# A change to a kernel

A Trainium2 kernel in Tile. Each change is traced through the code before it is run; then its result is given, and at the end why.

## The kernel

This version passes the check below. Parts that the changes do not touch are left out, as marked.

~~~python
from contextlib import ExitStack
import concourse.bass as bass
import concourse.tile as tile
from concourse import mybir
from concourse.masks import make_identity
from concourse._compat import with_exitstack
FP = mybir.dt.float32
BF = mybir.dt.bfloat16
HF = mybir.dt.float16
I32 = mybir.dt.int32
AF = mybir.ActivationFunctionType
ALU = mybir.AluOpType
PE = mybir.EngineType.PE
DVE = mybir.EngineType.DVE
SP = mybir.EngineType.SP
PSUM = bass.MemoryType.PSUM
DRAM = bass.MemoryType.DRAM
MC = 96
RW = 128
BIG = float(1 << 22)
PADV = 200.0
FMAX = 3.4028234663852886e38
DONE = mybir.DependencyInfo(mybir.DependencyClass.Sync, mybir.DependencyReason.DATA)
WHY = "index below its bound by construction"
@with_exitstack
def gnn(ctx, tc, xr, xT, sdt, dfl, eat, wm12, bm12, bme, wme, wnet, wo1, wo2, bo1,
        ew1, eb1, ew2, eb2, nw1, nb1, nw2, nb2, out, parts=None, lead=0):
    nc = tc.nc
    N = out.shape[0]
    NB = xr.shape[0] // 128
    NC = NB + 1
    NT = sdt.shape[0]
    NSTEP = NT + NB - 1
    NSP = -(-NSTEP // 16) * 16
    NG = -(-NSP // 128)
# ... lines 36 to 38 left out
    const = ctx.enter_context(tc.tile_pool(name="const", bufs=1))
    dram = ctx.enter_context(tc.tile_pool(name="dram", bufs=1, space=DRAM))
    idf = const.tile([128, 128], FP)
    make_identity(nc, idf)
    idb = const.tile([128, 128], BF)
    nc.vector.tensor_copy(idb, idf)
    iof = const.tile([128, 128], FP)
    nc.gpsimd.iota(iof, [[1, 128]], base=0, channel_multiplier=0,
                   allow_small_or_imprecise_dtypes=True)
    iop = const.tile([128, 1], FP)
    nc.gpsimd.iota(iop, [[0, 1]], base=0, channel_multiplier=1,
                   allow_small_or_imprecise_dtypes=True)
    iob = const.tile([128, 128], BF)
    nc.vector.tensor_copy(iob, iof)
    ones = const.tile([128, 128], FP)
    nc.vector.memset(ones, 1.0)
    dlT = const.tile([128, NSP], FP)
    gix = const.tile([128, NSP], I32)
    jrow = const.tile([1, NSP], I32)
    eps = const.tile([128, 1], FP)
    nc.vector.memset(eps, 1e-5)
    first = ExitStack()
    l0 = first.enter_context(tc.tile_pool(name="l0", bufs=1))
    upto = ExitStack()
    l0d = upto.enter_context(tc.tile_pool(name="l0d", bufs=1, side="right"))
    trm = l0d.tile([128, 128], BF)
# ... lines 65 to 67 left out
    tri = l0d.tile([128, 128], FP)
    nc.vector.tensor_scalar(tri, trm, 1.0, None, op0=ALU.add)
    ioh = l0d.tile([128, 128, 16], BF)
    nc.vector.tensor_copy(ioh, iob.unsqueeze(2).to_broadcast([128, 128, 16]))
    iol = l0d.tile([128, NC, 16], BF)
    nc.vector.tensor_copy(iol, iob[:, :NC].unsqueeze(2).to_broadcast([128, NC, 16]))
    hib = l0d.tile([128, NSP], BF)
    lob = l0d.tile([128, NSP], BF)
    posA = l0d.tile([128, NSP], I32)
    msg1 = l0.tile([128, NB, 3, MC], BF)
    msg2 = l0d.tile([128, NB, 3, MC], BF)
    m1f = msg1.rearrange("p b h c -> p (b h c)")
    m2f = msg2.rearrange("p b h c -> p (b h c)")
    wea = l0d.tile([128, MC], BF)
    wnet_s = l0.tile([97, MC], FP)
    nc.sync.dma_start(wnet_s, wnet)
    d_hi = dram.tile([NSP, 128], BF, name="d_hi")
    d_dl = dram.tile([NSP, 128], BF, name="d_dl")
    d_ea = dram.tile([NSP, 3, 16 * 128], BF, name="d_ea")
    d_we = dram.tile([3, 16, MC], BF, name="d_we")
    d_j = dram.tile([NG, 128], I32, name="d_j")
    d_A = dram.tile([NB * 128, 128], FP, name="d_A")
    d_b = dram.tile([3, 2 * MC], BF, name="d_b")
    d_e = dram.tile([3, 128], BF, name="d_e")
    d_c = dram.tile([NB, 3, 128], BF, name="d_c")
    def split3(eng, out3, x, scr):
        nc.scalar.copy(out3(0), x)
        eng.tensor_tensor(scr, x, out3(0), ALU.subtract)
        nc.scalar.copy(out3(1), scr)
        eng.tensor_tensor(out3(2), scr, out3(1), ALU.subtract)
    K = len(parts)
    pinfo = []
    for pi, (s0, s1) in enumerate(parts):
        s1e = min(s1, NSTEP)
        NS = -(-(min(NT, s1e - s0) + NB) // 4) * 4
        low = NT - s0 if s1e == NSTEP else max(0, s1e - NB - s0 + 1)
        d_X = dram.tile([(NS + 1) * 128, RW], FP, name=f"d_X{pi}")
        d_G = dram.tile([NS * 128, RW], FP, name=f"d_G{pi}")
        C0 = l0d.tile([128, NC], FP, name=f"C0_{pi}")
        endc = const.tile([128, NB], I32, name=f"endc{pi}")
        bsr = l0.tile([1, NS], I32, name=f"bsr{pi}")
        pinfo.append((s0, s1, s1e, NS, low, d_X, d_G, C0, endc, bsr))
    fills = [[] for _ in parts]
    def hots(pool, u):
        oh = pool.tile([128, 128, 16], BF, name="ohh")
        nc.vector.tensor_tensor(
            oh, ioh, hib[:, u:u + 16].unsqueeze(1).to_broadcast([128, 128, 16]), ALU.is_equal)
        ol = pool.tile([128, NC, 16], BF, name="ohl")
        nc.vector.tensor_tensor(
            ol, iol, lob[:, u:u + 16].unsqueeze(1).to_broadcast([128, NC, 16]), ALU.is_equal)
        return oh, ol
    def prep(pi, p1, p2, ps, fill):
        s0, s1, s1e, NS, low, d_X, d_G, C0, endc, bsr = pinfo[pi]
        for t0 in range(low, NS + 1, 16):
            k = min(16, NS + 1 - t0)
# ... lines 123 to 127 left out
        hp = ps.tile([128, NC], FP, name="hp", bufs=1)
# ... lines 129 to 134 left out
        cnt = p1.tile([128, NC], FP, name="q_cnt")
        nc.vector.tensor_copy(cnt, hp)
        pr = ps.tile([128, 2, NC], FP, name="pr", bufs=1)
        nc.tensor.matmul(pr[:, 0, :], ones, cnt, start=True, stop=True)
        nc.tensor.matmul(pr[:, 1, :], tri, cnt, start=True, stop=True)
        tot = p1.tile([128, NB], FP, name="q_tot")
        nc.vector.tensor_copy(tot, pr[:, 0, :NB])
        tbi = p1.tile([128, NB], I32, name="q_tbi")
        nc.vector.tensor_copy(tbi, tot)
        nc.vector.tensor_scalar(tbi, tbi, 7, None, op0=ALU.arith_shift_right)
        tb = p1.tile([128, NB], FP, name="q_tb")
        nc.vector.tensor_scalar(tb, tbi, 1.0, None, op0=ALU.add)
        ts = p1.tile([128, NB], FP, name="q_ts")
        nc.vector.tensor_tensor_scan(ts, ones[:, :NB], tb, 0.0, op0=ALU.mult, op1=ALU.add)
        nc.vector.tensor_tensor(ts, ts, tb, ALU.subtract)
        ebf = p1.tile([1, NB], FP, name="q_ebf")
        nc.vector.scalar_tensor_tensor(ebf, ts[0:1], 128.0, tot[0:1], op0=ALU.mult, op1=ALU.add)
        pf = ps.tile([NB, 1], FP, name="sm")
        nc.tensor.matmul(pf, ebf, ones[0:1, 0:1], start=True, stop=True)
        fix = p1.tile([NB, 8], I32, name="q_fix")
        nc.vector.tensor_scalar(fix, iof[:NB, :8], 16.0, pf, op0=ALU.mult, op1=ALU.add)
        for i in range(8):
# ... lines 157 to 161 left out
            for o in fills[pi][:len(fills[pi]) - i]:
                tc.add_manual_dep(f.ins, o.ins.name, DONE, reason="the rest is filled first")
# ... lines 164 to 168 left out
        en = p1.tile([128, NB], FP, name="q_en")
        nc.vector.scalar_tensor_tensor(en, C0[:, :NB], -1.0, cnt[:, :NB],
                                       op0=ALU.add, op1=ALU.add)
        emp = p1.tile([128, NB], FP, name="q_emp")
        nc.vector.tensor_scalar(emp, cnt[:, :NB], 0.0, BIG, op0=ALU.is_equal, op1=ALU.mult)
        nc.vector.tensor_tensor(endc, en, emp, ALU.max)
        pb = ps.tile([NB, 1], FP, name="sm")
        nc.tensor.matmul(pb, ts[0:1], ones[0:1, 0:1], start=True, stop=True)
        tsc = p1.tile([NB, 1], FP, name="q_tsc")
        nc.vector.tensor_copy(tsc, pb)
        iot = p1.tile([NB, NS], FP, name="q_iot")
        nc.gpsimd.iota(iot, [[1, NS]], base=0, channel_multiplier=0,
                       allow_small_or_imprecise_dtypes=True)
        cmp = p1.tile([NB, NS], FP, name="q_cmp")
        nc.vector.tensor_scalar(cmp, iot, tsc, None, op0=ALU.is_ge)
        for n0 in range(0, NS, 512):
            n = min(512, NS - n0)
            pq = ps.tile([1, 512], FP, name="sm")
# ... lines 187 to 191 left out
    q1 = q1s.enter_context(tc.tile_pool(name="q1", bufs=1))
    fill = q1.tile([128, 16 * RW], FP, name="fill")
    nc.vector.memset(fill, PADV)
    ng0 = min(NG, -(-parts[0][1] // 128))
    tix = [q1.tile([128, 1], I32, name=f"tix{g}") for g in range(NG)]
    j128 = [q1.tile([128, 1], FP, name=f"j128_{g}") for g in range(NG)]
    def steps(g, p2, ps):
        n = min(128, NSP - g * 128)
        r = slice(g * 128, g * 128 + n)
        sd = p2.tile([128, 256], I32, name="sd")
# ... lines 202 to 204 left out
        dl = p2.tile([128, 128], FP, name="dl")
        nc.vector.tensor_scalar(dl[:n], sd[:n, 128:], j128[g][:n], None, op0=ALU.subtract)
        va = p2.tile([128, 128], FP, name="va")
# ... lines 208 to 210 left out
        sv = p2.tile([128, 128], FP, name="sv")
        nc.vector.scalar_tensor_tensor(sv[:n], sd[:n, :128], float(-NB * 128), va[:n],
                                       op0=ALU.add, op1=ALU.mult)
        svi = p2.tile([128, 3, 128], I32, name="svi")
# ... lines 215 to 217 left out
        rw = p2.tile([128, 3, 128], BF, name="rw")
# ... lines 219 to 222 left out
        pt = ps.tile([128, 3, 128], BF, name="pt")
        for k in range(3):
            nc.tensor.transpose(pt[:, k, :n], rw[:n, k], idb[:n, :n])
        nc.scalar.copy(hib[:, r], pt[:, 0, :n])
        nc.scalar.copy(lob[:, r], pt[:, 1, :n])
        nc.scalar.copy(dlT[:, r], pt[:, 2, :n])
        gx = p2.tile([128, 128], FP, name="gx")
        nc.vector.scalar_tensor_tensor(gx[:, :n], lob[:, r], 128.0, hib[:, r],
                                       op0=ALU.mult, op1=ALU.add)
        nc.vector.tensor_scalar(gix[:, r], gx[:, :n], float(NB * 128 - 1), None, op0=ALU.min)
    def features(g, p1, eng):
        n = min(128, NSP - g * 128)
        ei = p1.tile([128, 16 * 128], FP, name="ei")
# ... lines 236 to 239 left out
        for c in range(0, 2048 + 3 * 256, 256):
            if c < 2048:
                if c % 512 == 0:
                    eh = p1.tile([128, 3, 512], BF, name="eh", bufs=3)
                q[c] = (eh[:n, :, c % 512:c % 512 + 256],
                        p1.tile([128, 256], FP, name="es", bufs=4)[:n], eh)
                nc.scalar.copy(q[c][0][:, 0], ei[:n, c:c + 256])
            a = c - 256
            if a in q:
                nc.vector.tensor_tensor(q[a][1], ei[:n, a:a + 256], q[a][0][:, 0], ALU.subtract)
            a -= 256
            if a in q:
                nc.scalar.copy(q[a][0][:, 1], q[a][1])
            a -= 256
            if a in q:
# ... lines 255 to 258 left out
    with ExitStack() as c2:
        p0 = c2.enter_context(tc.tile_pool(name="p0", bufs=1))
        fl = p0.tile([128, 2, NT], I32)
        ab = p0.tile([128, 2, NT], FP)
        ss = p0.tile([128, NT], FP)
        ww = p0.tile([128, NT], FP)
        scr = p0.tile([128, NT], FP)
        jcl = p0.tile([128, NG], I32)
        sidx = p0.tile([128, NG], FP)
        nc.gpsimd.iota(sidx, [[128, NG]], base=0, channel_multiplier=1,
                       allow_small_or_imprecise_dtypes=True)
        def where(c0, c1, gs):
# ... lines 271 to 288 left out
            for g in gs:
                tj = p0.tile([128, 2], FP, name="tj", bufs=2)
# ... lines 291 to 296 left out
                jc = p0.tile([128, 1], FP, name="jc", bufs=2)
# ... lines 298 to 301 left out
        p1 = c2.enter_context(tc.tile_pool(name="pa", bufs=1))
        p2 = c2.enter_context(tc.tile_pool(name="pb", bufs=2))
        ps = c2.enter_context(tc.tile_pool(name="ps_p", bufs=2, space=PSUM))
        for g in range(ng0):
            steps(g, p2, ps)
        def rest():
            we = p1.tile([16, MC], FP, name="we")
            nc.sync.dma_start(we, wme)
            weh = p1.tile([16, 3, MC], BF, name="weh")
            wes = p1.tile([16, MC], FP, name="wes")
# ... lines 312 to 315 left out
            wm_s = p1.tile([128, 2 * MC], FP, name="wm_s")
            nc.sync.dma_start(wm_s, wm12)
            bm_s = p1.tile([1, 2 * MC], FP, name="bm_s")
            nc.sync.dma_start(bm_s, bm12.unsqueeze(0))
            be_s = p1.tile([1, MC], FP, name="be_s")
            nc.sync.dma_start(be_s, bme.unsqueeze(0))
            nc.gpsimd.tensor_tensor(bm_s[:, :MC], bm_s[:, :MC], be_s, ALU.add)
            b3 = p1.tile([1, 3, 2 * MC], BF, name="b3")
            bs = p1.tile([1, 2 * MC], FP, name="bs")
            split3(nc.gpsimd, lambda i: b3[:, i], bm_s, bs)
            nc.sync.dma_start(d_b, b3)
            bm3 = p1.tile([3, 2 * MC], BF, name="bm3")
            nc.sync.dma_start(bm3, d_b)
            on3 = p1.tile([3, 128], BF, name="on3")
# ... lines 330 to 332 left out
            for b0 in range(0, NB, 4):
                nb = min(4, NB - b0)
                xt = p1.tile([128, 512], FP, name="xt", bufs=10)
                nc.sync.dma_start(xt[:, :nb * 128], xT[:, b0 * 128:(b0 + nb) * 128])
                xts.append(xt)
            for b0 in range(0, NB, 4):
                nb = min(4, NB - b0)
                xt = xts[b0 // 4]
                ms = p1.tile([128, 2, 4, MC], FP, name="ms", bufs=3)
                for k in range(0, nb, 2):
                    nk = min(2, nb - k)
                    pm = ps.tile([128, 2, 2 * MC], FP, name="pm")
# ... lines 345 to 348 left out
                    for t, m in ((1, msg2), (0, msg1)):
                        b = slice(b0 + k, b0 + k + nk)
                        x = pm[:, :nk, t * MC:(t + 1) * MC]
                        nc.scalar.copy(m[:, b, 0, :], x)
                        nc.vector.tensor_tensor(ms[:, t, k:k + nk], x, m[:, b, 0, :],
                                                ALU.subtract)
                yield
                for t, m in ((1, msg2), (0, msg1)):
                    b = slice(b0, b0 + nb)
                    nc.scalar.copy(m[:, b, 1, :], ms[:, t, :nb])
                    e = nc.vector if t else nc.gpsimd
                    e.tensor_tensor(m[:, b, 2, :], ms[:, t, :nb], m[:, b, 1, :], ALU.subtract)
# ... lines 361 to 371 left out
    def split_c(pool, C):
        hi = pool.tile([128, NC], BF, name="Chi")
        nc.vector.tensor_copy(hi, C)
        lo = pool.tile([128, NC], HF, name="Clo")
        nc.vector.tensor_tensor(lo, C, hi, ALU.subtract)
        return hi, lo
    def slots(pi, ld, oh, w, cw, hc, psn, psh):
        s0, s1, s1e, NS, low, d_X, d_G, C0, endc, bsr = pinfo[pi]
        n = -(-(s1e - s0) // 4)
        G = [dict() for _ in range(n)]
        rows, ohs = {}, {}
        def load(u):
            if u < s1e:
                nu = min(16, s1e - u)
                rows[u] = ld.tile([128, 16, 128], BF, name="hr")
                nc.sync.dma_start(rows[u][:, :nu], d_hi[u:u + nu].partition_broadcast(128))
        C = [None, None]
        load(s0)
        for i in range(-1, n + 2):
            if 0 <= i - 1 < n and (i - 1) % 2 == 0:
                Ca = C0
                if i > 1:
                    Ca = hc.tile([128, NC], FP, name="Ca")
                    nc.vector.tensor_tensor(Ca, C[0], C[1], ALU.add)
                C[:] = split_c(hc, Ca)
            g1 = G[i - 1] if 0 <= i - 1 < n else None
            g2 = G[i - 2] if 0 <= i - 2 < n else None
            if g1:
                nq = g1["nq"]
                sh = w.tile([128, 4, 128], BF, name="sh")
                nc.scalar.activation(sh[:, :nq], g1["ph"][:, :nq], AF.Relu)
                g1["sh"], g1["Ch"], g1["Cl"] = sh, C[0], []
            if g2:
                rk = w.tile([128, 4], FP, name="rk")
            for k in range(4):
                if g1 and k < g1["nq"]:
                    g1["Cl"].append(C[1])
                    Cn = cw.tile([128, NC], HF, name="Cn")
                    nc.vector.tensor_tensor(Cn, C[1], g1["pn"][:, k, :], ALU.add)
                    C[1] = Cn
                if g2 and k < g2["nq"]:
                    j2 = w.tile([128, NC], FP, name="j2")
                    nc.vector.scalar_tensor_tensor(
                        j2, g2["pg"][:, k, :], 1.0, g2["ohl"][:, :, g2["q"] + k], op0=ALU.mult,
                        op1=ALU.mult, accum_out=rk[:, k:k + 1])
            if g2:
                s = s0 + 4 * (i - 2)
                nc.scalar.copy(posA[:, s:s + g2["nq"]], rk[:, :g2["nq"]])
                g2.clear()
            if i + 1 < n:
                g = G[i + 1]
                s = s0 + 4 * (i + 1)
                q = (s - s0) % 16
                if q == 0:
                    load(s + 16)
                    ohs[s] = hots(oh, s)
                nq = min(4, s1e - s)
                hT = w.tile([128, 4, 128], BF, name="hT")
                nc.vector.tensor_scalar(hT[:, :nq], rows[s - q][:, q:q + nq], iop, None,
                                        op0=ALU.is_equal)
                g.update(q=q, nq=nq, hT=hT, ohh=ohs[s - q][0], ohl=ohs[s - q][1])
            if 0 <= i < n:
                g = G[i]
                ph = psh.tile([128, 4, 128], FP, name="ph")
                for k in range(g["nq"]):
                    nc.tensor.matmul(ph[:, k, :], g["hT"][:, k, :], g["hT"][:, k, :],
                                     start=True, stop=False)
                    nc.tensor.matmul(ph[:, k, :], idb, trm, start=False, stop=True)
                g["ph"] = ph
            if i >= 0 and (i < n or g1):
                sn = psn.tile([128, 2, 4, NC], FP, name="sn")
            if 0 <= i < n:
                for k in range(g["nq"]):
                    nc.tensor.matmul(sn[:, 0, k, :], g["ohh"][:, :, g["q"] + k],
                                     g["ohl"][:, :, g["q"] + k], start=True, stop=True)
                g["pn"] = sn[:, 0]
            if g1:
                for k in range(g1["nq"]):
                    nc.tensor.matmul(sn[:, 1, k, :], g1["hT"][:, k, :], g1["Ch"],
                                     start=True, stop=False)
                    nc.tensor.matmul(sn[:, 1, k, :], g1["hT"][:, k, :], g1["Cl"][k],
                                     start=False, stop=False)
                    nc.tensor.matmul(sn[:, 1, k, :], g1["sh"][:, k, :],
                                     g1["ohl"][:, :, g1["q"] + k], start=False, stop=True)
                g1["pg"] = sn[:, 1]
            yield s0 + 4 * max(0, i - 1)
    def d_phase(pi, ld, w, Rs, psp):
        s0, s1, s1e, NS, low, d_X, d_G, C0, endc, bsr = pinfo[pi]
        n = -(-(s1e - s0) // 4)
        G = [dict() for _ in range(n)]
        scs = []
        sup = {}
        def load(u):
            if u >= s1e:
                return
            nu = min(16, s1e - u)
            dr = ld.tile([128, 16, 128], BF, name="dr")
            nc.sync.dma_start(dr[:, :nu], d_dl[u:u + nu].partition_broadcast(128))
            ea = ld.tile([128, 16, 128], BF, name="ea")
            for h in range(0, 8, 3):
                nh = min(3, 8 - h)
                nc.sync.dma_start(
                    ea[16 * h:16 * (h + nh), :nu],
                    d_ea[u:u + nu, :nh].rearrange("s h (c e) -> (h c) s e", c=16))
            sup[u] = [dr, ea]
        load(s0)
        for i in range(-1, n + 1):
            if i >= 1:
                g = G[i - 1]
                s, nq = s0 + 4 * (i - 1), g["nq"]
                R = Rs[(i - 1) % len(Rs)]
                nc.scalar.copy(R[:, :nq, :MC], g["pp"][:, :nq, :])
                nc.scalar.copy(R[:, :nq, MC], hib[:, s:s + nq])
                for k in range(nq):
                    x = nc.gpsimd.indirect_dma_start(
                        out=d_X, out_offset=bass.IndirectOffsetOnAxis(
                            ap=posA[:, s + k:s + k + 1], axis=0),
                        in_=R[:, k, :], in_offset=None, bounds_check=NS * 128 - 1,
                        oob_is_err=False)
                    for o in scs[1:]:
                        tc.declare_no_dep(x.ins, o.ins, reason="slots are distinct")
                    for o in scs[:1] or fills[pi]:
                        tc.add_manual_dep(x.ins, o.ins.name, DONE,
                                          reason="slots are filled first")
                    scs.append(x)
                g.clear()
            if i + 1 < n:
                g = G[i + 1]
                s = s0 + 4 * (i + 1)
                q = (s - s0) % 16
                if q == 0:
                    load(s + 16)
                    _, jv = nc.values_load_multi_w_load_instructions(
                        jrow[0:1, s:min(s + 16, s1e)], engines=[PE], min_val=0, max_val=NB - 1,
                        skip_runtime_bounds_check_because=WHY)
                    sup[s].append(jv)
                nq = min(4, s1e - s)
                dr, ea, jv = sup[s - q]
                oT = w.tile([128, 4, 128], BF, name="oT")
                nc.vector.tensor_scalar(oT[:, :nq], dr[:, q:q + nq], iop, None, op0=ALU.is_equal)
                g.update(q=q, nq=nq, oT=oT, ea=ea, jv=jv)
            if 0 <= i < n:
                g = G[i]
                pp = psp.tile([128, 4, MC], FP, name="pp")
                for k in range(g["nq"]):
                    nc.tensor.matmul(pp[:, k, :], g["ea"][:, g["q"] + k, :], wea,
                                     start=True, stop=False)
                    for h in range(3):
                        nc.tensor.matmul(
                            pp[:, k, :], g["oT"][:, k, :],
                            m2f[:, bass.ds(g["jv"][g["q"] + k] * (3 * MC) + h * MC, MC)],
                            start=False, stop=(h == 2))
                g["pp"] = pp
            yield
    def s_phase(pi, cs, wx, w, wl, pss):
        s0, s1, s1e, NS, low, d_X, d_G, C0, endc, bsr = pinfo[pi]
        RTs, AGs, Lp, Sp = cs
        n = NS // 4
        G = [dict() for _ in range(n)]
        bv = None
        def load(i):
            if i < n:
                X = wx.tile([128, 4, RW], FP, name="X")
                nc.sync.dma_start(
                    X, d_X[i * 512:(i + 1) * 512].rearrange("(k p) c -> p k c", k=4))
                G[i]["X"] = X
        def at(i):
            return G[i] if 0 <= i < n else None
        for i in range(3):
            load(i)
        for i in range(-1, n + 9):
            load(i + 3)
            g = at(i - 1)
            if g:
                L = wl.tile([128, 513], BF, name="L", bufs=2)
                nc.scalar.copy(L[:, 1:], g["pl"].rearrange("p k e -> p (k e)"))
                nc.scalar.copy(L[:, 0:1], Lp)
                Lp = L[:, 512:513]
                g["L"] = L
            g = at(i - 3)
            if g:
                U = w.tile([128, 4, MC], FP, name="U")
                nc.vector.tensor_tensor(U, g["pE"], g["X"][:, :, :MC], ALU.add)
                g["U"] = U
            g = at(i - 5)
            if g:
                g["RT"] = RTs[i % 2]
                nc.scalar.activation(g["RT"][:MC, :], g["pU"].rearrange("p k e -> p (k e)"),
                                     AF.Relu)
            g = at(i + 1)
            if g:
                lb = w.tile([128, 4], BF, name="lb")
                nc.vector.tensor_copy(lb, g["X"][:, :, MC])
                g["lb"] = lb
            g = at(i - 7)
            if g:
                SC = w.tile([MC, 512], FP, name="SC")
                nc.vector.tensor_tensor_scan(SC, g["me"], g["pM"], Sp, op0=ALU.mult, op1=ALU.max)
                Sp = SC[:, 511:512]
                g["SC"] = SC
            g = at(i - 9)
            if g:
                AG = AGs[i % 2]
                nc.scalar.copy(AG[:, :, :MC], g["pT"])
                nc.scalar.dma_start(
                    d_G[(i - 9) * 512:(i - 8) * 512].rearrange("(k p) c -> p k c", k=4), AG)
                g.clear()
            g = at(i - 1)
            if g:
                L = g["L"]
                oS = w.tile([128, 4, 128], BF, name="oS")
                nc.vector.tensor_scalar(oS.rearrange("p k e -> p (k e)"), L[:, 1:], iop, None,
                                        op0=ALU.is_equal)
                me = wl.tile([MC, 512], BF, name="me")
                nc.vector.tensor_tensor(me, L[:MC, 1:], L[:MC, :512], ALU.is_equal)
                g["oS"], g["me"] = oS, me
            g = at(i)
            if g:
                pl = pss.tile([128, 4, 128], FP, name="pl")
                for k in range(4):
                    nc.tensor.matmul(pl[:, k, :], g["lb"][:, k:k + 1].to_broadcast([128, 128]),
                                     idb, start=True, stop=True)
                g["pl"] = pl
            g = at(i - 2)
            if g:
                if (i - 2) % 4 == 0:
                    t = (i - 2) * 4
                    _, bv = nc.values_load_multi_w_load_instructions(
                        bsr[0:1, t:min(t + 16, NS)], engines=[PE], min_val=0, max_val=NB - 1,
                        skip_runtime_bounds_check_because=WHY)
                pE = pss.tile([128, 4, MC], FP, name="pE")
                for k in range(4):
                    for h in range(3):
                        nc.tensor.matmul(
                            pE[:, k, :], g["oS"][:, k, :],
                            m1f[:, bass.ds(bv[(i - 2) % 4 * 4 + k] * (3 * MC) + h * MC, MC)],
                            start=(h == 0), stop=(h == 2))
                g["pE"] = pE
            g = at(i - 4)
            if g:
                pU = pss.tile([MC, 4, 128], FP, name="pU")
                for k in range(4):
                    nc.tensor.transpose(pU[:, k, :], g["U"][:, k, :], idf)
                g["pU"] = pU
            g = at(i - 6)
            if g:
                pM = pss.tile([MC, 512], FP, name="pM")
                nc.tensor.matmul(pM, wnet_s, g["RT"], start=True, stop=True)
                g["pM"] = pM
            g = at(i - 8)
            if g:
                pT = pss.tile([128, 4, 128], FP, name="pT")[:, :, :MC]
                for k in range(4):
                    nc.tensor.transpose(pT[:, k, :], g["SC"][:, k * 128:(k + 1) * 128],
                                        idf[:MC, :MC])
                g["pT"] = pT
            yield
    def end_rows(pi, b0, nb, a):
        NS, d_G, endc = pinfo[pi][3], pinfo[pi][6], pinfo[pi][8]
        for k in range(nb):
            nc.gpsimd.indirect_dma_start(
                out=a[:, k, :], out_offset=None, in_=d_G,
                in_offset=bass.IndirectOffsetOnAxis(ap=endc[:, b0 + k:b0 + k + 1], axis=0),
                bounds_check=NS * 128 - 1, oob_is_err=False)
    def ends(pi, w):
        if pi == 0:
            nc.gpsimd.memset(aggm, 0.0)
        for b0 in range(0, NB, 4):
            nb = min(4, NB - b0)
            if pi == 0:
                end_rows(pi, b0, nb, aggm[:, b0:b0 + nb, :])
            else:
                a = w.tile([128, 4, MC], FP, name="ea")[:, :nb]
                nc.gpsimd.memset(a, 0.0)
                end_rows(pi, b0, nb, a)
                nc.vector.tensor_tensor(aggm[:, b0:b0 + nb, :], aggm[:, b0:b0 + nb, :], a, ALU.max)
            yield
    def mix(main, *others):
        main, n = main
        others = [[g, k, 0] for g, k in others]
        i = 0
        for _ in main:
            i += 1
            for o in others:
                while o[2] < o[1] and o[2] * n < i * o[1]:
                    next(o[0], None)
                    o[2] += 1
        for o in others:
            while o[2] < o[1]:
                next(o[0], None)
                o[2] += 1
    def nd(pi):
        return -(-(pinfo[pi][2] - pinfo[pi][0]) // 4) + 2
    right = dict(side="right")
    c2 = upto
    if True:
        lr = c2.enter_context(tc.tile_pool(name="xr", bufs=2, **right))
        oh = c2.enter_context(tc.tile_pool(name="xo", bufs=2, **right))
        w = c2.enter_context(tc.tile_pool(name="xw", bufs=3, **right))
        cw = c2.enter_context(tc.tile_pool(name="xc", bufs=12, **right))
        hc = c2.enter_context(tc.tile_pool(name="xh", bufs=3, **right))
        rp = c2.enter_context(tc.tile_pool(name="xp", bufs=1, **right))
        psn = c2.enter_context(tc.tile_pool(name="xn", bufs=1, space=PSUM, **right))
        Rs = []
        for i in range(3):
            r = rp.tile([128, 4, RW], FP, name=f"R{i}")
            nc.vector.memset(r[:, :, MC + 1:], 0.0)
            Rs.append(r)
        done = [0]
        def slot_gen():
            for pi in range(K):
                for v in slots(pi, lr, oh, w, cw, hc, psn, psn):
                    done[0] = v
                    yield
                done[0] = pinfo[pi][1]
        sg = slot_gen()
        def d_gen(pi):
            s = pinfo[pi][0]
            for i, _ in enumerate(d_phase(pi, lr, w, Rs, psn)):
                while done[0] < min(s + 4 * (i + 2), pinfo[pi][2]):
                    next(sg)
                yield
        def d_lead(pi):
            s = pinfo[pi][0]
            while done[0] < min(s + 8, pinfo[pi][2]):
                next(sg)
        eng = {PE, DVE, mybir.EngineType.Activation}
        with tc.manual_schedule(engines=eng):
            with ExitStack() as c3:
                p1 = c3.enter_context(tc.tile_pool(name="ya", bufs=1))
                p2 = c3.enter_context(tc.tile_pool(name="yb", bufs=2))
                ps = c3.enter_context(tc.tile_pool(name="yp", bufs=1, space=PSUM))
                def later():
                    for g in range(ng0, NG):
                        steps(g, p2, ps)
                        yield
                    for pi in range(1, K):
                        yield from prep(pi, q1, p2, ps, fill)
                    for g in range(ng0, NG):
                        yield from features(g, p1, nc.sync)
                nl = NG - ng0 + 11 * (NG - ng0) + sum(
                    (pinfo[p][1] - pinfo[p][0]) // 16 + 2 for p in range(1, K))
                d_lead(0)
                mix((d_gen(0), nd(0)), (later(), nl), (sg, lead))
            q1s.close()
            with ExitStack() as c3:
                cp = c3.enter_context(tc.tile_pool(name="sc", bufs=1))
                wx = c3.enter_context(tc.tile_pool(name="sx", bufs=7))
                ws = c3.enter_context(tc.tile_pool(name="sw", bufs=2))
                wl = c3.enter_context(tc.tile_pool(name="sl", bufs=8))
                pss = c3.enter_context(tc.tile_pool(name="sp", bufs=1, space=PSUM))
                RTs = []
                for i in range(2):
                    t = cp.tile([97, 512], FP, name=f"RT{i}")
                    nc.vector.memset(t[96:97, :], 1.0)
                    RTs.append(t)
                AGs = []
                for i in range(2):
                    t = cp.tile([128, 4, RW], FP, name=f"AG{i}")
                    nc.vector.memset(t[:, :, MC:], 0.0)
                    AGs.append(t)
                Lp = cp.tile([128, 1], BF, name="L0")
                nc.vector.memset(Lp, 255.0)
                Sp = cp.tile([MC, 1], FP, name="S0")
                nc.vector.memset(Sp, 0.0)
                cs = (RTs, AGs, Lp, Sp)
                def s_gen(pi):
                    return s_phase(pi, cs, wx, ws, wl, pss), pinfo[pi][3] // 4 + 10
                for pi in range(1, K):
                    d_lead(pi)
                    mix((d_gen(pi), nd(pi)), s_gen(pi - 1))
                upto.close()
                keep = ctx.enter_context(tc.tile_pool(name="keep", bufs=1, **right))
                aggm = keep.tile([128, NB, MC], FP)
                mix(s_gen(K - 1), *[(ends(p, ws), 13) for p in range(K - 1)])
    first.close()
    x1 = keep.tile([128, NB, 128], FP)
    x1T = keep.tile([128, NB * 128], FP)
    Bt = keep.tile([128, NB * 128], FP)
    with ExitStack() as c2:
        p1 = c2.enter_context(tc.tile_pool(name="n1", bufs=1))
        w = c2.enter_context(tc.tile_pool(name="nw", bufs=3))
        ps = c2.enter_context(tc.tile_pool(name="np", bufs=2, space=PSUM))
        wo1_s = p1.tile([128, 128], FP)
        nc.sync.dma_start(wo1_s, wo1)
        wo2_s = p1.tile([97, 128], FP)
        nc.sync.dma_start(wo2_s, wo2)
        bo = p1.tile([97, 128], FP)
        nc.sync.dma_start(bo[96:97, :], bo1)
        nc.vector.tensor_tensor(wo2_s[96:97, :], wo2_s[96:97, :], bo[96:97, :], ALU.add)
        ew1_s = p1.tile([128, 256], FP)
        nc.sync.dma_start(ew1_s, ew1)
        eb1_s = p1.tile([128, 128], FP)
        nc.sync.dma_start(eb1_s, eb1.partition_broadcast(128))
        aTs = []
        for i in range(2):
            aT = p1.tile([97, 512], FP, name=f"aT{i}")
            nc.vector.memset(aT[96:97, :], 1.0)
            aTs.append(aT)
        bs = list(range(0, NB, 4))
        Q = [dict() for _ in bs]
        def rows(t):
            q, b0 = Q[t], bs[t]
            nb = min(4, NB - b0)
            c = slice(b0 * 128, (b0 + nb) * 128)
            q["xt"] = w.tile([128, 512], FP, name="xt2")
            nc.sync.dma_start(q["xt"][:, :nb * 128], xT[:, c])
            q["xb"] = w.tile([128, 4, 128], FP, name="xb")
            nc.sync.dma_start(q["xb"][:, :nb], xr[c].rearrange("(k p) c -> p k c", k=nb))
            ag = aggm[:, b0:b0 + nb, :]
            if K > 1:
                a = w.tile([128, 4, MC], FP, name="ea")[:, :nb]
                nc.vector.memset(a, 0.0)
                end_rows(K - 1, b0, nb, a)
                nc.vector.tensor_tensor(ag, ag, a, ALU.max)
            else:
                nc.vector.memset(ag, 0.0)
                end_rows(0, b0, nb, ag)
            fin = w.tile([128, 4, MC], FP, name="fin")
            nc.vector.tensor_scalar(fin[:, :nb], ag, FMAX, 0.0, op0=ALU.min, op1=ALU.max)
            nc.vector.scalar_tensor_tensor(fin[:, :nb], ag, FMAX, fin[:, :nb], op0=ALU.is_lt,
                                           op1=ALU.mult)
            q["fin"] = fin
        def out_mlp(t):
            q, b0 = Q[t], bs[t]
            nb = min(4, NB - b0)
            pa = ps.tile([MC, 4, 128], FP, name="pa")
            for k in range(nb):
                nc.tensor.transpose(pa[:, k, :], q["fin"][:, k, :], idf)
            aT = aTs[t % 2]
            nc.scalar.copy(aT[:MC, :nb * 128], pa[:, :nb, :].rearrange("p k e -> p (k e)"))
            po = ps.tile([128, 4, 128], FP, name="po")
            for k in range(nb):
                kk = slice(k * 128, (k + 1) * 128)
                nc.tensor.matmul(po[:, k, :], q["xt"][:, kk], wo1_s, start=True, stop=False)
                nc.tensor.matmul(po[:, k, :], aT[:, kk], wo2_s, start=False, stop=True)
            h = w.tile([128, 4, 128], FP, name="h")
            nc.vector.tensor_tensor(h[:, :nb], po[:, :nb], q["xb"][:, :nb], ALU.add)
            st = w.tile([128, 4, 6], FP, name="st")
            mv = w.tile([128, 4, 2], FP, name="mv")
            for k in range(nb):
                nc.vector.bn_stats(st[:, k, :], h[:, k, :])
            for k in range(nb):
                nc.vector.bn_aggr(mv[:, k, :], st[:, k, :])
            q["h"], q["mv"] = h, mv
        def scales(w, mv, nb, rs, nm):
            sd = w.tile([128, nb], FP, name="sd")
            nc.scalar.activation(sd, mv[:, :nb, 1], AF.Sqrt, bias=eps)
            nc.vector.reciprocal(rs[:, :nb], sd)
            nc.vector.scalar_tensor_tensor(nm[:, :nb], mv[:, :nb, 0], -1.0, rs[:, :nb],
                                           op0=ALU.mult, op1=ALU.mult)
        def norm(t):
            q, b0 = Q[t], bs[t]
            nb = min(4, NB - b0)
            rs = w.tile([128, 4], FP, name="rs")
            nm = w.tile([128, 4], FP, name="nm")
            scales(w, q["mv"], nb, rs, nm)
            for k in range(nb):
                nc.scalar.activation(x1[:, b0 + k, :], q["h"][:, k, :], AF.Identity,
                                     bias=nm[:, k:k + 1], scale=rs[:, k:k + 1])
        def edge_tables(t):
            q, b0 = Q[t], bs[t]
            nb = min(4, NB - b0)
            c = slice(b0 * 128, (b0 + nb) * 128)
            px = ps.tile([128, 4, 128], FP, name="px")
            for k in range(nb):
                nc.tensor.transpose(px[:, k, :], x1[:, b0 + k, :], idf)
            nc.scalar.copy(x1T[:, c], px[:, :nb].rearrange("p k e -> p (k e)"))
            A = w.tile([128, 4, 128], FP, name="A")
            for k in range(0, nb, 2):
                nk = min(2, nb - k)
                pab = ps.tile([128, 2, 256], FP, name="pab")
                for i in range(nk):
                    b = b0 + k + i
                    nc.tensor.matmul(pab[:, i, :], x1T[:, b * 128:(b + 1) * 128], ew1_s,
                                     start=True, stop=True)
                nc.scalar.copy(A[:, k:k + nk, :], pab[:, :nk, :128])
                b = b0 + k
                nc.vector.tensor_tensor(
                    Bt[:, b * 128:(b + nk) * 128].rearrange("p (k c) -> p k c", k=nk),
                    pab[:, :nk, 128:],
                    eb1_s.unsqueeze(1).to_broadcast([128, nk, 128]), ALU.add)
            nc.sync.dma_start(d_A[c].rearrange("(k p) c -> p k c", k=nb), A[:, :nb])
            q.clear()
        nt = len(bs)
        for t in range(nt + 3):
            for d, f in ((0, rows), (3, edge_tables), (2, norm), (1, out_mlp)):
                if 0 <= t - d < nt:
                    f(t - d)
    keep2 = ctx.enter_context(tc.tile_pool(name="keep2", bufs=1))
    acc = keep2.tile([128, NB * 129], FP)
    nc.vector.memset(acc, 0.0)
    pre = keep2.tile([128, NB * 128], FP)
    W2 = keep2.tile([128, 128], FP)
    e9 = keep2.tile([9, 128], BF)
    with ExitStack() as c2:
        hp = c2.enter_context(tc.tile_pool(name="lh", bufs=1))
        ld = c2.enter_context(tc.tile_pool(name="ll", bufs=2))
        ga = c2.enter_context(tc.tile_pool(name="lg", bufs=3))
        w = c2.enter_context(tc.tile_pool(name="lw", bufs=3))
        ps = c2.enter_context(tc.tile_pool(name="lp", bufs=2, space=PSUM))
        ps4 = c2.enter_context(tc.tile_pool(name="lq", bufs=4, space=PSUM))
        ps1 = c2.enter_context(tc.tile_pool(name="lr", bufs=1, space=PSUM))
        hs = []
        for i in range(3):
            h = hp.tile([128, 4, 129], FP, name=f"h{i}")
            nc.vector.memset(h[:, :, 128:129], 1.0)
            hs.append(h)
        def aside():
            nw1_s = hp.tile([128, 2, 128], FP)
            nc.sync.dma_start(nw1_s, nw1.rearrange("(t p) c -> p t c", t=2))
            nb1_s = hp.tile([128, 1], FP)
            nc.sync.dma_start(nb1_s, nb1)
            nb2_s = hp.tile([128, 128], FP)
            nc.sync.dma_start(nb2_s, nb2.partition_broadcast(128))
            e2 = hp.tile([128, 129], FP)
            nc.sync.dma_start(e2[:, :128], ew2)
            nc.sync.dma_start(e2[:, 128:129], eb2)
            pw = ps1.tile([128, 512], FP, name="pw")
            nc.tensor.transpose(pw[:, :128], e2[:, :128], idf)
            eT = hp.tile([128, 128], FP)
            nc.scalar.copy(eT, pw[:, :128])
            yield
            pw = ps1.tile([128, 512], FP, name="pw")
            nc.tensor.matmul(pw[:, :128], eT, nw1_s[:, 1, :], start=True, stop=True)
            nc.scalar.copy(W2, pw[:, :128])
            yield
            pw = ps1.tile([128, 512], FP, name="pw")
            nc.tensor.matmul(pw[0:1, :128], e2[:, 128:129], nw1_s[:, 1, :], start=True, stop=True)
            er = hp.tile([1, 4, 128], FP)
            nc.scalar.copy(er[:, 3], pw[0:1, :128])
            e3 = hp.tile([1, 3, 128], BF)
            split3(nc.vector, lambda i: e3[:, i], er[:, 3], er[:, 0])
# ... lines 905 to 908 left out
            for b0 in range(0, NB, 4):
                nb = min(4, NB - b0)
                c = slice(b0 * 128, (b0 + nb) * 128)
                pw = ps1.tile([128, 512], FP, name="pw")
# ... lines 913 to 920 left out
        for u in range(0, NSTEP, 16):
            nu = min(16, NSTEP - u)
            dr = ld.tile([128, 16, 128], BF, name="dr")
# ... lines 924 to 927 left out
            for q in range(0, nu, 4):
# ... lines 929 to 931 left out
                a = ga.tile([128, 4, 128], FP, name="ga")
# ... lines 933 to 936 left out
                oT = w.tile([128, 4, 128], FP, name="oT2")
# ... lines 938 to 942 left out
                pz = ps.tile([128, 4, 128], FP, name="pz")
# ... lines 944 to 949 left out
                for k in range(nq):
                    oE = w.tile([128, 128], FP, name="oE")
                    nc.vector.tensor_scalar(oE, iob, dlT[:, s + k:s + k + 1], None,
                                            op0=ALU.is_equal)
                    pS = ps4.tile([128, 129], FP, name="pS")
# ... lines 955 to 959 left out
    with ExitStack() as c2:
        p1 = c2.enter_context(tc.tile_pool(name="m1", bufs=1))
        w = c2.enter_context(tc.tile_pool(name="mw", bufs=3))
        ps = c2.enter_context(tc.tile_pool(name="mp", bufs=2, space=PSUM))
        nw2_s = p1.tile([128, 128], FP)
        nc.sync.dma_start(nw2_s, nw2)
        a3 = acc.rearrange("p (b c) -> p b c", b=NB)
        pC = ps.tile([128, 4, 128], FP, name="pS")
        nc.tensor.transpose(pC[:NB, 0, :], a3[:, :, 128], idf)
        c3 = p1.tile([NB, 3, 128], BF)
        cs = p1.tile([NB, 2, 128], FP)
        nc.scalar.copy(cs[:, 1], pC[:NB, 0, :])
        split3(nc.vector, lambda i: c3[:, i], cs[:, 1], cs[:, 0])
        nc.sync.dma_start(d_c, c3)
        c9 = p1.tile([9, NB * 128], BF)
# ... lines 975 to 978 left out
        mv = p1.tile([128, NB, 2], FP)
        rs = p1.tile([128, NB], FP)
        nm = p1.tile([128, NB], FP)
        bs = list(range(0, NB, 4))
        Q = [dict() for _ in bs]
        def sums(t):
            q, b0 = Q[t], bs[t]
            nb = min(4, NB - b0)
            pS = ps.tile([128, 4, 128], FP, name="pS")
            for k in range(nb):
                nc.tensor.transpose(pS[:, k, :], a3[:, b0 + k, :128], idf)
            sT = w.tile([128, 512], FP, name="sT")
            nc.scalar.copy(sT[:, :nb * 128], pS[:, :nb].rearrange("p k e -> p (k e)"))
            q["sT"] = sT
        def hidden(t):
            q, b0 = Q[t], bs[t]
            nb = min(4, NB - b0)
            n = nb * 128
            c = slice(b0 * 128, (b0 + nb) * 128)
            ph = ps.tile([128, 512], FP, name="phT")
            nc.tensor.matmul(ph[:, :n], W2, q["sT"][:, :n], start=True, stop=False)
            nc.tensor.matmul(ph[:, :n], e9, c9[:, c], start=False, stop=True)
            hT = w.tile([128, 512], FP, name="hT2")
            nc.vector.tensor_tensor(hT[:, :n], ph[:, :n], pre[:, c], ALU.add)
            nc.scalar.activation(hT[:, :n], hT[:, :n], AF.Gelu)
            q["hT"] = hT
        def update(t):
            q, b0 = Q[t], bs[t]
            nb = min(4, NB - b0)
            pu = ps.tile([128, 4, 128], FP, name="pu")
# ... lines 1009 to 1012 left out
            st = w.tile([128, 4, 6], FP, name="st2")
# ... lines 1014 to 1018 left out
        def finish(b0, b1):
            scales(p1, mv[:, b0:b1], b1 - b0, rs[:, b0:b1], nm[:, b0:b1])
            for g0 in range(b0, b1, 4):
                nb = min(4, b1 - g0)
                o = w.tile([128, 4, 128], FP, name="o")
# ... lines 1024 to 1048 left out
def layout(x, src, dst, edge_attr_16, L0_gnn_W_m1, L0_gnn_b_m1, L0_gnn_W_m2, L0_gnn_b_m2,
# ... lines 1050 to 1054 left out
    N, E = x.shape[0], src.shape[0]
    NB, NT = -(-N // 128), -(-E // 128)
    xr = np.zeros((NB * 128, 128), np.float32)
    xr[:N] = a(x)
    st = np.full((NT * 128,), NB * 128 - 1, np.int32)
    dt = st.copy()
    st[:E] = a(src)
    dt[:E] = a(dst)
# ... lines 1063 to 1067 left out
    d = dict(
# ... lines 1069 to 1078 left out
        nb1=a(L1_gnn_nb1)[:, None], nw2=a(L1_gnn_nW2), nb2=a(L1_gnn_nb2))
    return {k: np.ascontiguousarray(v) for k, v in d.items()}, (N, 128)
def kernel(**inputs):
    import concourse.bacc as bacc
    from concourse.bass_utils import run_bass_kernel_spmd
    arrays, shape = layout(**inputs)
    nc = bacc.Bacc("TRN2", target_bir_lowering=False, num_devices=1)
    args = {k: nc.dram_tensor(f"in_{k}", v.shape, mybir.dt.from_np(v.dtype),
                              kind="ExternalInput").ap() for k, v in arrays.items()}
    out = nc.dram_tensor("out_0", shape, FP, kind="ExternalOutput").ap()
    with tile.TileContext(nc) as tc:
        gnn(tc, out=out, **args)
    r = run_bass_kernel_spmd(nc, [{f"in_{k}": v for k, v in arrays.items()}], core_ids=[0])
    return r.results[0]["out_0"]
~~~

## The check

Each version is built for the chip and then run in the instruction-level simulator with its race detector on. The run must end, and the outputs must be finite and agree with the reference within bounds. A version can fail by a data race, a semaphore race, a deadlock, NaN or inf, wrong values, a read of memory that it has not written, or a refusal by the build. The simulator fills memory that was never written with NaN and refuses most reads of bytes that still belong to an earlier tile. Tile gives a tile its slot at its first write; tiles of one tag take their slots in the order in which the code first writes them, while other ready work may be reordered; a deadlock over slots is found when the kernel is built.

## Change 1, to the kernel above

~~~diff
--- before.py
+++ after.py
@@ -539,7 +539,7 @@
             return G[i] if 0 <= i < n else None
         for i in range(3):
             load(i)
-        for i in range(-1, n + 9):
+        for i in range(-1, n + 10):
             load(i + 3)
             g = at(i - 1)
             if g:
@@ -569,12 +569,13 @@
                 nc.vector.tensor_tensor_scan(SC, g["me"], g["pM"], Sp, op0=ALU.mult, op1=ALU.max)
                 Sp = SC[:, 511:512]
                 g["SC"] = SC
+            if 0 <= i - 10 < n:
+                nc.scalar.dma_start(
+                    d_G[(i - 10) * 512:(i - 9) * 512].rearrange("(k p) c -> p k c", k=4),
+                    AGs[(i - 1) % 3])
             g = at(i - 9)
             if g:
-                AG = AGs[i % 2]
-                nc.scalar.copy(AG[:, :, :MC], g["pT"])
-                nc.scalar.dma_start(
-                    d_G[(i - 9) * 512:(i - 8) * 512].rearrange("(k p) c -> p k c", k=4), AG)
+                nc.scalar.copy(AGs[i % 3][:, :, :MC], g["pT"])
                 g.clear()
             g = at(i - 1)
             if g:
@@ -726,7 +727,7 @@
                     nc.vector.memset(t[96:97, :], 1.0)
                     RTs.append(t)
                 AGs = []
-                for i in range(2):
+                for i in range(3):
                     t = cp.tile([128, 4, RW], FP, name=f"AG{i}")
                     nc.vector.memset(t[:, :, MC:], 0.0)
                     AGs.append(t)
@@ -736,7 +737,7 @@
                 nc.vector.memset(Sp, 0.0)
                 cs = (RTs, AGs, Lp, Sp)
                 def s_gen(pi):
-                    return s_phase(pi, cs, wx, ws, wl, pss), pinfo[pi][3] // 4 + 10
+                    return s_phase(pi, cs, wx, ws, wl, pss), pinfo[pi][3] // 4 + 11
                 for pi in range(1, K):
                     d_lead(pi)
                     mix((d_gen(pi), nd(pi)), s_gen(pi - 1))
~~~

### Trace

1. The diff, hunk by hunk.
 - Loop bound in `s_phase`: `n + 9` becomes `n + 10`, one more trip and one more yield.
 - Write-out: the DMA to `d_G` moves one trip later and ahead of the copy. It covers block `i - 10` from `AGs[(i - 1) % 3]`. The copy of block `i - 9` now goes to `AGs[i % 3]`.
 - `for i in range(3)` for the AG tiles: a third tile `AG2` in pool "sc", [128, 4, 128] FP, 2048 bytes per partition, with its own memset.
 - `s_gen`: the count given to `mix` goes from `NS // 4 + 10` to `+ 11`.

2. Loop bound. `range(-1, n + 10)` holds n + 11 values, the last being i = n + 9. There the new condition gives i - 10 = n - 1, the last block. The older stages call `at(i - k)` with k at most 9, so at i = n + 9 even `at(i - 9)` is `at(n)`, which returns None. `load(i + 3)` is guarded by `if i < n`. The extra trip therefore issues the last DMA and nothing else.

3. Does the DMA read the tile that holds its own block?
 - First trip with a copy: i = 9, block 0 goes into `AGs[0]`. The DMA condition is 0 <= -1, false.
 - i = 10: the DMA takes block 0 from `AGs[9 % 3]` = `AGs[0]`, rows 0 to 511. The copy puts block 1 in `AGs[1]`.
 - i = 11: the DMA takes block 1 from `AGs[1]`; the copy puts block 2 in `AGs[2]`.
 - i = 12: the DMA takes block 2 from `AGs[2]`; block 3 goes to `AGs[0]`.
 - Middle, i = 25: block 15 from `AGs[24 % 3]` = `AGs[0]`. Block 15 was copied at i = 24 into `AGs[0]`.
 - Last, i = n + 9: block n - 1 from `AGs[(n + 8) % 3]`, copied at i = n + 8 into the same index.
 The index used by the read is always that of the previous trip's write, and the rows `(i - 10) * 512:(i - 9) * 512` end at n * 512 = NS * 128, the height of `d_G`.

4. Does the copy overwrite a tile whose DMA is still reading? The tile filled at trip i is sent at i + 1 and filled again at i + 3. The copy at i + 3 writes after the DMA in program order, so the write-after-read is seen on the access history of that tile and Tile emits the wait. Issue order on the Activation queue alone would not be enough, because the Trainium skill (DMA: Bandwidth & Descriptors) says that only the full semaphore count shows a DMA's completion; the ordering here is that completion wait. In the other direction the DMA reads what the ACT copy wrote a trip earlier, and the same tracking orders it by the copy's completion. Both orders have their line: the tiles are ordinary pool tiles written by `nc.scalar.copy` and read by `nc.scalar.dma_start`, outside any critical section.

5. Can the new position block the Activation queue? The region runs under `tc.manual_schedule(engines=eng)` with Activation in the set, so ACT follows code order. At trip i the DMA waits for a copy earlier on the same queue. That copy waits for `pT`, whose transposes were written at trip i - 2 in code, counted from the DMA's trip. The copy at trip i waits for the DMA of trip i - 2, also earlier. Every wait points backward in code, so no cycle arises from these edges. Neighbours: before the DMA on ACT stand the L copies and the `AF.Relu`, after it the AG copy, none of which depends on this DMA.

6. PSUM `pT`, one slot in pool "sp". The copy reads `g["pT"]` of block i - 9, made at trip i - 1, before `pT` of block i - 8 is made later in trip i. The copy stays in that place, and `g.clear()` follows it. Does the delayed DMA need anything from the cleared dict? It uses only `AGs`, which persists in pool "sc". Nothing dangles.

7. Padding columns. The DMA sends all 128 columns while the copy writes only `:MC`. `nc.vector.memset(t[:, :, MC:], 0.0)` sits inside the loop that now runs three times, so `AG2` has columns 96 to 127 written. Columns 0 to 95 of each tile are written by the copy before the first DMA of that tile. No unwritten byte is read.

8. Generator counts. `mix` advances an "other" exactly `o[1]` times. With n + 11 yields and the count `pinfo[pi][3] // 4 + 11`, the last `next` runs the body for i = n + 9, which holds the last DMA. Had the count stayed at + 10, block n - 1 of the parts driven as others would never have been issued; the fourth hunk closes that. When `s_gen(K - 1)` is main, the `for` exhausts it and n only paces the others.

9. Readers of `d_G`. `ends(p, ws)` for p < K - 1 starts in the last `mix`, after the earlier ones have issued every block. `end_rows(K - 1, ...)` comes in `rows`, after the main generator has ended. Both gathers follow all writes in code, and `d_G` is a dram-pool tile, so the gathers wait for the writes.

10. Hand-over between parts. Part p ends with a DMA from `AGs[(n + 8) % 3]`; part p + 1 first writes `AGs[0]` at its i = 9. If those are the same tile, the tracked write-after-read covers it. `RTs`, `Lp` and `Sp` are not altered.

11. Interleaving shifts slightly, because `o[2] * n < i * o[1]` uses a larger count. `s_phase(pi - 1)` and `d_phase(pi)` touch different `d_X`, and their pools differ ("sx", "sw", "sl", "sp" against the x pools). Slots of each tag are still written in code order. The X ring keeps the same span: loaded at j - 3, last read at j + 3, seven slots.

12. Space. NB is guessed as 40, the blocks that the 10 `xt` buffers hold at once; they do not bound NB. With NB = 40 the two message tables take 23040 bytes each, the s pools about 47 KiB and the x pools about 53 KiB, roughly 165 to 175 KiB with the constants against about 208 KiB. The extra 2048 bytes is small growth. The count of steps comes from `layout`, partly left out, and is not guessed at.

13. Operands. The source stays a [128, 4, 128] FP tile and the destination a [128, 4, 128] FP view, a plain HWDGE copy without cast or transpose, which is legal from ACT.

14. Weighing. No fault was found. The riskiest new access is the delayed DMA reading `AGs[(i - 1) % 3]`; it is closed by the copy's index `i % 3` one trip earlier, and its last issue by the `+ 11` count. The forecast is that the version passes, with remaining doubt only over space and the unseen sizes.

Verdict before the run: it passes the check (chance of passing: 95 in 100).

### Result

The version passed the check.

## Why change 1 passed

A near version produced NaN or inf:

~~~text
NonfiniteError: d_G1_120 has 12288 nan elements, 100% of the runs that the gather moves
~~~

From that version to this one:

~~~diff
--- before.py
+++ after.py
@@ -570,5 +570,5 @@
                 Sp = SC[:, 511:512]
                 g["SC"] = SC
-            if at(i - 10):
+            if 0 <= i - 10 < n:
                 nc.scalar.dma_start(
                     d_G[(i - 10) * 512:(i - 9) * 512].rearrange("(k p) c -> p k c", k=4),
~~~

The easiest break is the guard of the delayed write-out. At trip `i` the copy of block `i - 9` into `AGs[i % 3]` is followed by `g.clear()`, so one trip later, when that block's DMA is due, `G[i - 10]` is an empty dict.

`at` returns `G[i] if 0 <= i < n else None`. An empty dict is false in Python, so the near version's `if at(i - 10):` is never true: no block of any part is sent to `d_G`. The gather in `end_rows` then meets only unwritten DRAM, which the simulator fills with NaN. The message fits: 12288 elements are 128 rows of 96 columns (`MC = 96`), one gather, all NaN, in `d_G1_120`, by its name likely the `d_G` of part 1.

The passing line `if 0 <= i - 10 < n:` tests the index and does not look at the dict. The rule that decides, an empty dict is false, follows from the code; the message confirms the missing writes.

The rest of the path holds too. The tile filled at trip `i` is sent at `i + 1` and refilled at `i + 3`, and both `n + 10` and the `+ 11` count let block n - 1 be issued.

On a chip. No chip run of this version is shown, and a pass in the simulator leaves that open.

The trace in hindsight. The forecast was right. Step 6 decided it, with step 3 for the indices: it asked whether the delayed DMA needs anything from the cleared dict and answered that it "uses only `AGs`". It did not say that a guard through `at` would have failed, though steps 2 and 3 apply the index condition.

Recounted: n + 11 trips; block 15 copied at i = 24 and sent at i = 25, both `AGs[0]`; message tables 23040 bytes each at NB = 40.

Step 12 rests partly on a guess: NB = 40 is taken from the `xt` buffers, which do not bound it, and its KiB total depends on sizes from `layout`, which is only partly printed. The pass settles that the tiles fit in this build.

To carry over. When a stage is moved a trip later, check that its guard does not read state that an earlier stage has already cleared: here a dict emptied by `g.clear()` would have silently switched the DMA off.
